# A change to a kernel

A Trainium2 kernel in raw Bass. Each change is traced through the code before it is run; then its result is given, and at the end why.

## The inputs

The reference program's inputs, by name, type and shape:

~~~text
x: float32 [16, 128, 512]
ctx_2048: float32 [16, 128, 512]
L0_xattn_w: float32 [512]
L0_xattn_u: float32 [512]
L0_ffn_gate_w: float32 [8, 512]
L0_ffn_expert_gate_w: float32 [8, 256, 512]
L0_ffn_expert_up_w: float32 [8, 256, 512]
L0_ffn_expert_down_w: float32 [8, 512, 256]
L0_ffn_shared_gate_w: float32 [1024, 512]
L0_ffn_shared_up_w: float32 [1024, 512]
L0_ffn_shared_down_w: float32 [512, 1024]
L0_ffn_shared_expert_gate_w: float32 [1, 512]
~~~

## The kernel

This version passes the check below. Parts that the changes do not touch are left out, as marked.

~~~python
from contextlib import ExitStack
import concourse.bass as bass
from concourse import mybir
F32, F16, I32, U32 = mybir.dt.float32, mybir.dt.float16, mybir.dt.int32, mybir.dt.uint32
ALU, ACT, AX = mybir.AluOpType, mybir.ActivationFunctionType, mybir.AxisListType
ds = bass.ds
P = 128
B, T, H = 16, 128, 512
E, IE, IS, TOPK = 8, 256, 1024, 2
HC = H // P
IC = IE // P
SU = IS // IE
NSLOT = (TOPK * B * T + E * (P - 1)) // P
GUW, DW = HC * 2 * IE, IC * H
UW = GUW + DW
LAG = 2
NX = LAG + 1
NB = 6
SPLIT0 = 1
XS = 1024.0
EPS = 1e-5
RN = E + 1
SHARED, ROUTER = E, E + 1
S_GU, S_D, TANH, KAPPA, YINV = range(5)
HI_LO = [(0, 0), (0, 1), (1, 0)]
# ... lines 26 to 39 stand in the diff
def span(ap, start, n):
    return ap[:, start:start + n] if isinstance(start, int) else ap[:, ds(start, n)]
def rows(dram, t):
    return dram[t * P:(t + 1) * P, :] if isinstance(t, int) else dram[ds(t * P, P), :]
SQUARED_IN = [2] + list(range(3, 2 * E - 2, 2))
def squares_of(i):
    return SQUARED_IN.index(i) if i in SQUARED_IN else None
# ... lines 47 to 50 left out
class Link:
    def __init__(self, eng, sem):
        self.eng, self.sem, self.n = eng, sem, 0
    def __call__(self, ins):
        self.n += 1
        ins.then_inc(self.sem, 1)
        self.eng.wait_ge(self.sem, self.n)
def build(nc, x, ctx_t, wu, wr, wgu, wd, out):
    ctx = ExitStack()
    with ctx:
        def sb(name, shape, dt=F32):
            return ctx.enter_context(nc.sbuf_tensor(name, shape, dt))
        def bank(name):
            return ctx.enter_context(nc.psum_tensor(name, [P, 512], F32))
        def sems(names):
            return [ctx.enter_context(nc.semaphore(n)) for n in names.split()]
# ... lines 67 to 69 left out
        wall = sb("wall", [P, SH0 + SU * UW])
        wall16 = wall[:, :].bitcast(F16)
        xt = sb("xt", [P, NX * 2 * H], F16)
        xb, cb = sb("xb", [P, NB * XW]), sb("cb", [P, 2 * H])
        kb, yb, xnb = sb("kb", [P, H]), sb("yb", [P, H]), sb("xnb", [P, H])
# ... lines 75 to 79 left out
        ident, ones, tri = sb("ident", [P, P]), sb("ones", [P, P]), sb("tri", [P, P])
        wkvc, wu_sb = sb("wkvc", [P, 8, HC]), sb("wu_sb", [P, 2 * HC])
        wr_raw, wr_hl = sb("wr_raw", [P, HC * RN]), sb("wr_hl", [P, 2, HC * RN], F16)
        st6, mv, nrm = sb("st6", [P, 2, 6]), sb("mv", [P, 2, 2]), sb("nrm", [P, 2, 4])
        mhalf, warm = sb("mhalf", [P, 1]), sb("warm", [P, 1])
        ssq, ssqe = sb("ssq", [P, 2 * SU]), sb("ssqe", [P, 4])
        scw, scf, sci = sb("scw", [P, 2]), sb("scf", [P, 10]), sb("sci", [P, 9], I32)
        scl = sb("scl", [P, (E + 2) * 5])
        lgt, mx8, ix8 = sb("lgt", [P, RN]), sb("mx8", [P, 8]), sb("ix8", [P, 8], U32)
        sg = sb("sg", [P, 1])
        lga, mxa, chosen = sb("lga", [P, B * E]), sb("mxa", [P, B]), sb("chosen", [P, TOPK])
        gate = sb("gate", [P, B])
        ones2, mask, pos2 = sb("ones2", [P, TOPK, E]), sb("mask", [P, E]), sb("pos2", [P, TOPK, E])
        starts, counts, pos = sb("starts", [P, E]), sb("counts", [P, E]), sb("pos", [P, E])
        posf = sb("posf", [P, TOPK])
        posi, toki, listi = sb("posi", [P, B * TOPK], I32), sb("toki", [P, B], I32), sb("listi", [P, 1], I32)
# ... lines 96 to 101 stand in the diff
        r_d, r_sum, r_inv = taken(B * E), taken(B), taken(B)
        r_cnt, r_tiles, r_end, r_off = taken(E).bitcast(I32), taken(E), taken(E), taken(E)
# ... lines 104 to 111 stand in the diff
        HT, DN = bank("HT"), bank("DN")
        small_ld, x_ld, c_ld, e_ld = sems("small_ld x_ld c_ld e_ld")
# ... lines 114 to 120 stand in the diff
        scans, nd, rcp, ymul, y_rdy, y_t, x1_rdy, stat2, agg2, norm2 = sems(
            "scans nd rcp ymul y_rdy y_t x1_rdy stat2 agg2 norm2")
        xn_rdy, xn_t, x_hi, x_lo, logits, lg_rdy, gate_tanh, top, gated = sems(
            "xn_rdy xn_t x_hi x_lo logits lg_rdy gate_tanh top gated")
# ... lines 125 to 134 stand in the diff
                return wall[:, WKV0 + ((t % 2) * 4 + r) * H:WKV0 + ((t % 2) * 4 + r + n) * H]
            return wall[:, ds((t % 2) * (4 * H) + (WKV0 + r * H), n * H)]
        def wkv_chunk(t, r, c):
            off = WKV0 + r * H + c * T
            if isinstance(t, int):
                return wall[:, (t % 2) * 4 * H + off:(t % 2) * 4 * H + off + T]
            return wall[:, ds((t % 2) * (4 * H) + off, T)]
        def part(buf, t):
            return buf[:, (t % 2) * H:(t % 2 + 1) * H] if isinstance(t, int) else buf[:, ds((t % 2) * H, H)]
        def xrow(t):
            return span(xb, (t % NB) * XW, H)
        def xt_row(t, lo):
            return span(xt, (t % NX) * (2 * H) + lo * H, H)
        def split(base, off, n):
            return wall16[:, 2 * base + off:2 * base + off + n] if isinstance(base, int) \
                else wall16[:, ds(base * 2 + off, n)]
        def gate_up(base, lo, c, n=1):
            return split(base, lo * GUW + c * 2 * IE, n * 2 * IE)
        def down(base, lo, c, n=1):
            return split(base, 2 * GUW + lo * DW + c * H, n * H)
        def scale(row, k):
            return span(scl, row * 5 + k, 1)
        def sh_base(s):
            return SH0 + s * UW
        def plain(eng, n):
            if not isinstance(n, int):
                eng.sem_inc(waited, 1)
        block = ctx.enter_context(nc.Block())
        @block.sync
        def _(sp):
            def load_x(t):
                wait_from(sp, out_st, (t - (NB - 1)) * 16)
                wait_from(sp, x_ld, t * 16)
                sp.dma_start(xrow(t), rows(x, t)).then_inc(x_ld, 16)
            def load_ctx(t):
                wait_from(sp, y_rdy, t - 1)
                wait_from(sp, c_ld, t * 16)
                sp.dma_start(part(cb, t), rows(ctx_t, t)).then_inc(c_ld, 16)
            def store_xn(t):
                sp.wait_ge(xn_rdy, t + 1)
                sp.dma_start(rows(xn_dram, t)[:, 0:H], xnb[:]).then_inc(xn_st, 16)
            def store_sum(j):
                sp.wait_ge(dn_free, j + 1)
                wait_from(sp, out_st, j * 16)
                sp.dma_start(rows(out, j), xrow(j)).then_inc(out_st, 16)
            def store_probs(k, first, last):
                sp.wait_ge(rt, PROBS * (k + 1))
                sp.dma_start(xn_dram[first * P:last * P, H:XW].rearrange("(t p) e -> p t e", p=P),
                             r_d[:, first * E:last * E].rearrange("p (t e) -> p t e", e=E)).then_inc(probs_st, 16)
            def load_expert(e):
                base = (e + 1) * UW
                wait_from(sp, e_ld, e * 32)
                if e >= 2:
                    sp.wait_ge(sh_gu_lo, SU)
                    sp.wait_ge(sh_d_lo, SU)
                src = (wgu[e], wd[e]) if isinstance(e, int) else tuple(
                    w[ds(e, 1), :, :].rearrange("a p n -> (a p) n") for w in (wgu, wd))
                sp.dma_start(span(wall, base, GUW), src[0]).then_inc(e_ld, 16)
                sp.dma_start(span(wall, base + GUW, DW), src[1]).then_inc(e_ld, 16)
            sp.dma_start(wu_sb[:], wu).then_inc(small_ld, 16)
            sp.dma_start(wr_raw[:], wr).then_inc(small_ld, 16)
            load_x(0)
            load_ctx(0)
            for s in range(SU):
                sp.dma_start(span(wall, (4 + s) * UW, GUW), wgu[E + s]).then_inc(sh_ld[s], 16)
                sp.dma_start(span(wall, (4 + s) * UW + GUW, DW), wd[E + s]).then_inc(sh_ld[s], 16)
                if s == 0:
                    load_x(1)
                    load_ctx(1)
# ... lines 204 to 210 stand in the diff
            load_expert(0)
            def turn(i, j, sq_e, hi_e, ws_e, lo_e):
                if 0 < i < B - 1:
                    load_ctx(i + 1)
                if i == 1:
                    load_expert(1)
# ... lines 217 to 227 left out
            sp.wait_ge(y_rdy, B)
            load_expert(E - 1)
            store_xn(B - 1)
            store_sum(B - LAG - 1)
            store_probs(1, PART, B)
            for j in range(B - LAG, B - 1):
# ... lines 234 to 241 stand in the diff
            link(pool.memset(ones[:], 1.0))
            link(pool.memset(ident[:], 0.0))
            link(pool.affine_select(out=ident[:], in_=ident[:], compare_op=ALU.not_equal, fill=1.0,
                                    base=0, pattern=[[-1, P]], channel_multiplier=1))
            link(pool.iota(decay[:], [[0, HC], [1, T]], base=0, channel_multiplier=0,
                           allow_small_or_imprecise_dtypes=True))
            for buf in (ssqe, ssq, scf, sci):
                link(pool.memset(buf[:], 0))
            link(pool.memset(mhalf[:], -0.5))
            assert link.n == CONSTS_FIRST
            def other_consts():
                link(pool.affine_select(out=tri[:], in_=ones[:], compare_op=ALU.is_gt, fill=0.0,
# ... lines 254 to 260 stand in the diff
                pool.memset(yb[:], 0.0).then_inc(ids_zero, 1)
                pool.iota(xnb[:, 0:P].bitcast(I32), [[1, P]], base=PADS, channel_multiplier=0).then_inc(ids_zero, 1)
            def norm(t, k, stats_rdy, steps, used):
                pool.wait_ge(stats_rdy, t + 1)
                wait_from(pool, used, t)
                nc.gpsimd.tensor_scalar(nrm[:, k, 0:1], mv[:, k, 1:2], EPS, None, ALU.add).then_inc(steps, 1)
                pool.wait_ge(steps, t * NORM_STEPS + 1)
                nc.gpsimd.tensor_tensor(nrm[:, k, 2:3], nrm[:, k, 0:1], mhalf[:], ALU.pow).then_inc(steps, 1)
                pool.wait_ge(steps, t * NORM_STEPS + 2)
                nc.gpsimd.tensor_scalar(nrm[:, k, 3:4], nrm[:, k, 2:3], mv[:, k, 0:1], -1.0, ALU.mult,
                                        ALU.mult).then_inc(steps, 1)
            def first_product(t):
                pool.wait_ge(c_ld, t * 16 + 16)
                pool.wait_ge(exps, t + 1)
                nc.gpsimd.tensor_tensor(wkv(t, 1), wkv(t, 0), part(cb, t), ALU.mult).then_inc(v1, 1)
            def second_product(t):
                nc.gpsimd.tensor_tensor(wkv(t, 3), wkv(t, 2), part(cb, t), ALU.mult).then_inc(v2, 1)
            def quotient(t):
                pool.wait_ge(rcp, t * HC + HC)
                wait_from(pool, y_t, t)
                if t == 0:
                    pool.wait_ge(ids_zst, ZEROS * 16)
                nc.gpsimd.tensor_tensor(yb[:], wkv(t, 3), wkv(t, 2), ALU.mult).then_inc(ymul, 1)
                pool.wait_ge(ymul, t + 1)
                nc.gpsimd.tensor_scalar(yb[:].rearrange("p (c t) -> p c t", t=T)[:, :, 0:1],
                                        part(cb, t).rearrange("p (c t) -> p c t", t=T)[:, :, 0:1], 1.0, None,
                                        ALU.mult).then_inc(y_rdy, 1)
# ... lines 288 to 297 left out
            def scales(k, row):
                base = 0 if isinstance(k, int) and k == 0 else k * SCALE_STEPS + 1
                TS, n = nc.gpsimd.tensor_scalar, 0
                def step(ins, wait=True):
# ... lines 302 to 304 left out
                    if wait:
                        pool.wait_ge(scale_step, base + n)
# ... lines 307 to 321 left out
            def scatter(t):
                if t == 0:
                    pool.wait_ge(ids_zst, ZEROS * 16)
                pool.wait_ge(listed, t * LIST_STEPS + LIST_STEPS)
                for k in range(t * TOPK, (t + 1) * TOPK):
                    pool.indirect_dma_start(ids_dram, bass.IndirectOffsetOnAxis(ap=posi[:, k:k + 1], axis=0),
                                            toki[:, t:t + 1], None).then_inc(scattered, 16)
            def shared_d_lo(s):
                raw, base = (4 + s) * UW, sh_base(s)
# ... lines 331 to 343 left out
            nc.gpsimd.tensor_scalar(scale(ROUTER, YINV), scale(ROUTER, TANH), 2.0, None,
                                    ALU.mult).then_inc(scale_step, 1)
# ... lines 346 to 352 left out
            def turn(i, j, sq_e, hi_e, ws_e, lo_e):
# ... lines 354 to 356 left out
                if i >= 3:
                    pool.wait_ge(masked, (i - 2) * 2)
# ... lines 359 to 385 left out
            expert_lo(E - 2, 1)
            expert_lo(E - 2, 2)
            for t in range(B - 3, B):
                scatter(t)
            pool.wait_ge(rt_pos, 1)
            pool.wait_ge(scattered, TOPK * B * 16)
# ... lines 392 to 422 stand in the diff
            def square(src, junk, n, out1):
                nc.scalar.activation(junk, src, ACT.Square, accum_out=out1).then_inc(sq, 1)
            act.wait_ge(consts, CONSTS_FIRST)
            nc.scalar.activation(warm[:], mhalf[:], ACT.Tanh).then_inc(tables_act, 1)
            act.wait_ge(tables, WKVC)
            nc.scalar.activation(wkvc[:, 6, :], wkvc[:, 5, :], ACT.Exp).then_inc(tables_act, 1)
            act.wait_ge(small_ld, 32)
            square(wr_raw[:], junk[:, 0:HC * RN], HC * RN, ssqe[:, 0:1])
            def first_norm(t):
                act.wait_ge(norm1, (t + 1) * NORM_STEPS)
                wait_from(act, k_t, t)
                nc.scalar.activation(kb[:], xrow(t), ACT.Identity, bias=nrm[:, 0, 3:4],
                                     scale=nrm[:, 0, 2:3]).then_inc(k_rdy, 1)
            def second_norm(t):
# ... lines 437 to 439 left out
                if isinstance(t, int) and t == 0:
                    act.wait_ge(ids_zst, ZEROS * 16)
                nc.scalar.activation(xnb[:], xrow(t), ACT.Identity, bias=nrm[:, 1, 3:4],
                                     scale=nrm[:, 1, 2:3]).then_inc(xn_rdy, 1)
# ... lines 444 to 449 left out
            def act_hi(t):
                act.wait_ge(xn_t, t + 1)
                if not isinstance(t, int) or t >= NX:
                    act.wait_ge(gu, (t - NX + 1) * SU)
                nc.scalar.activation(xt_row(t, 0), XT[:], ACT.Copy, scale=XS).then_inc(x_hi, 1)
            def router_out(t):
                act.wait_ge(logits, t + 1)
                wait_from(act, top, t * TOP_STEPS)
                nc.scalar.activation(lgt[:], LG[:, 0:RN], ACT.Copy, scale=scale(ROUTER, YINV)).then_inc(lg_rdy, 1)
                act.wait_ge(lg_rdy, t + 1)
                wait_from(act, gated, t * GATE_STEPS)
                nc.scalar.activation(sg[:], lgt[:, E:E + 1], ACT.Tanh, scale=0.5).then_inc(gate_tanh, 1)
            def probs_exp(k, first, last):
                act.wait_ge(rt, k * PROBS + 1)
                nc.scalar.activation(r_d[:, first * E:last * E], r_d[:, first * E:last * E], ACT.Exp).then_inc(rt_exp, 1)
            def unit_tanh(n, par, row):
# ... lines 466 to 468 left out
                nc.scalar.activation(th[par][:], GU[par][:, 0:IE], ACT.Tanh, scale=scale(row, TANH)).then_inc(tanh, 1)
# ... lines 470 to 479 left out
            def shared_gu_hi(s):
                act.wait_ge(scale_step, 2 * SCALE_STEPS + 1)
                nc.scalar.activation(gate_up(sh_base(s), 0, 0, HC), span(wall, (4 + s) * UW, GUW), ACT.Copy,
                                     scale=scale(SHARED, S_GU)).then_inc(sh_gu_hi, 1)
            def shared_d_split(s):
                raw = span(wall, (4 + s) * UW + GUW, DW)
                nc.scalar.activation(down(sh_base(s), 0, 0, IC), raw, ACT.Copy,
                                     scale=scale(SHARED, S_D)).then_inc(sh_d_hi, 1)
                act.wait_ge(sh_d_hi, s + 1)
                nc.scalar.activation(raw, raw, ACT.Copy, scale=scale(SHARED, S_D)).then_inc(sh_d_ws, 1)
            def expert_square(e, k):
# ... lines 491 to 493 left out
                act.wait_ge(sq, e * 3 + (2 * SU + 1 + k))
                n = GUW // 2
                square(span(wall, (e + 1) * UW + k * n, n), junk[:], n, ssqe[:, (0, 2, 1)[k]:(0, 2, 1)[k] + 1])
            def expert_piece(e, k):
# ... lines 498 to 502 left out
                if k < 3:
                    hi = split(e * UW, k * half, half) if k < 2 else down(e * UW, 0, 0, IC)
                    nc.scalar.activation(hi, raw, ACT.Copy, scale=scale(e, S_GU if k < 2 else S_D)).then_inc(w_hi, 1)
                else:
                    act.wait_ge(w_hi, e * 3 + (2 + k - 3))
                    nc.scalar.activation(raw, raw, ACT.Copy, scale=scale(e, S_GU if k < 5 else S_D)).then_inc(w_ws, 1)
# ... lines 509 to 518 left out
            nc.scalar.activation(wr_hl[:, 0, :], wr_raw[:], ACT.Copy, scale=scale(ROUTER, S_GU)).then_inc(w_hi, 1)
# ... lines 520 to 568 left out
            def gathered_hi(j, r):
                act.wait_ge(g_t, j + 1)
                wait_from(act, gu, N_EXP + j - 1)
                nc.scalar.activation(xe[r][:, 0:H], XT[:], ACT.Copy, scale=XS).then_inc(g_hi, 1)
# ... lines 573 to 599 left out
            unit_hi(n + 2, 0)
            gathered_hi(0, 0)
            unit_tanh(n + 3, 1, SHARED)
            def expert_unit(j, r, ahead=True):
                e = act.value_load(span(eidi[0:1, :], j, 1), min_val=0, max_val=E - 1)
                if ahead:
                    gathered_hi(j + 1, 1 - r)
# ... lines 607 to 618 stand in the diff
            def transposes(dst, src, n, done):
                for c in range(n):
                    ins = nc.tensor.transpose(dst[:, c * P:(c + 1) * P], src[:, c * P:(c + 1) * P], ident[:])
                ins.then_inc(done, 1)
            def keys_t(t):
                pe.wait_ge(k_rdy, t + 1)
                wait_from(pe, kp1, t)
                transposes(KT, kb, HC, k_t)
            def y_back(t):
                pe.wait_ge(y_rdy, t + 1)
                wait_from(pe, x1_rdy, t)
                transposes(YT, yb, HC, y_t)
# ... lines 631 to 646 left out
            def sum_squares(k, squares, routed):
# ... lines 648 to 650 left out
                if isinstance(k, int) and k == 1:
                    nc.tensor.matmul(LG[:, 0:2 * SU], ones[:], ssq[:], start=True, stop=True).then_inc(sq_sum, 1)
# ... lines 653 to 655 left out
            def ranks(t, routed=None):
                pe.wait_ge(masked, t * 2 + 2)
                pe.wait_ge(lg_rdy, t + 2 if routed is None else routed)
                nc.tensor.matmul(LG[:, 16:16 + E], tri[:], mask[:], start=True, stop=True)
                nc.tensor.matmul(LG[:, 16 + E:16 + 2 * E], ones[:], mask[:], start=True, stop=True).then_inc(ranked, 1)
# ... lines 661 to 670 left out
            def down_products(n, par, base, start, stop, sums):
                pe.wait_ge(h_lo, n + 1)
                if start:
                    wait_from(pe, dn_free, sums)
                for m in range(3 * IC):
                    c, (hp, wp) = m // 3, HI_LO[m % 3]
                    ins = nc.tensor.matmul(DN[:], hx[par][:, hp * IE + c * P:hp * IE + (c + 1) * P],
                                           down(base, wp, c), start=start and m == 0, stop=stop and m == 3 * IC - 1)
                ins.then_inc(dn, 1)
            def unit(n, par, lhs, base, before, between=None, beyond=None):
                wait_from(pe, h_rdy, n - 1)
                products(par, lhs, base, 0, 3)
                if between is not None:
                    between()
                products(par, lhs, base, 3, 6)
                if before is not None:
                    down_products(n - 2, par, *before)
                if not (isinstance(n, int) and n == 0):
                    hidden_t(n - 1, 1 - par)
                if beyond is not None:
                    beyond()
                products(par, lhs, base, 6, 3 * HC).then_inc(gu, 1)
            def shared_down(j, u):
                return sh_base(u), u == 0, u == SU - 1, j
            def shared_units(j, beside=lambda u: None, between={}, beyond={}):
                lhs = lambda xp, c: span(xt, (j % NX) * (2 * H) + (xp * H + c * P), P)
                pe.wait_ge(x_lo, j + 1)
                for u in range(SU):
                    if j == 0:
                        pe.wait_ge(sh_gu_lo, u + 1)
                    if u >= 2:
                        before = shared_down(j, u - 2)
                    else:
                        before = None if j == 0 else shared_down(j - 1, SU - 2 + u)
                    if before is not None and SU * j + u - 2 < SU:
                        pe.wait_ge(sh_d_lo, SU * j + u - 1)
                    unit(SU * j + u, u % 2, lhs, sh_base(u), before, between.get(u), beyond.get(u))
                    beside(u)
            pe.wait_ge(consts, CONSTS_FIRST)
# ... lines 710 to 712 left out
            pe.wait_ge(consts, CONSTS)
# ... lines 714 to 718 left out
            def turn(i, j, sq_e, hi_e, ws_e, lo_e):
                def beside(u):
                    if u == 0:
                        if i >= 4:
                            pe.wait_ge(listed, (i - 4) * LIST_STEPS + 2)
# ... lines 724 to 735 left out
            def gathered_t(j, r):
                pe.wait_ge(gather[r], 16 * (j // GATHERS + 1) if isinstance(j, int)
                           else ((j - r) // GATHERS) * 16 + 16)
                wait_from(pe, g_lo, j)
                transposes(XT, xg[r], HC, g_t)
            def listed_before(t):
                pe.wait_ge(listed, (t - 1) * LIST_STEPS + 2)
# ... lines 743 to 750 left out
            def last_of_mix(u):
# ... lines 752 to 757 left out
                if u == 3:
                    pe.wait_ge(listed, (B - 1) * LIST_STEPS + 2)
                    sum_squares(1 + E, 2 * SU + 1 + 3 * E, B)
            def last_steps(u):
                if u == 1:
                    pe.wait_ge(ids_f, 1)
                    nc.tensor.transpose(KT[:, 0:NSLOT], ids_float, ident[0:NSLOT, 0:NSLOT]).then_inc(ids_t, 1)
            shared_units(B - LAG, last_of_mix, between={0: third_last_ranks},
                         beyond={1: last_router, 2: last_ranks})
# ... lines 767 to 795 stand in the diff
            def grid(ap):
                return ap.rearrange("p (c t) -> p c t", t=T)
            def keys(t):
                dve.wait_ge(k_t, t + 1)
                wait_from(dve, ymul, t - 1)
                TT(wkv(t, 1), KT[:], growth[:], ALU.subtract).then_inc(kp1, 1)
            def scan_e(t):
                dve.wait_ge(c_ld, t * 16 + 16)
                dve.wait_ge(v1, t + 1)
                nc.vector.tensor_tensor_scan(wkv(t, 0), decay[:], wkv(t, 0), 0.0, ALU.mult, ALU.add).then_inc(scans, 1)
            def scan_ev(t):
                nc.vector.tensor_tensor_scan(wkv(t, 1), decay[:], wkv(t, 1), 0.0, ALU.mult, ALU.add).then_inc(scans, 1)
            def add_now(t):
                dve.wait_ge(scans, t * 2 + 2)
                dve.wait_ge(v2, t + 1)
                now, before = grid(wkv(t, 2, 2))[:, :, 1:T], grid(wkv(t, 0, 2))[:, :, 0:T - 1]
                TT(now, now, before, ALU.add).then_inc(nd, 1)
# ... lines 813 to 828 left out
            def residual_and_stats(t):
                dve.wait_ge(y_t, t + 1)
                TT(xrow(t), YT[:], xrow(t), ALU.add).then_inc(x1_rdy, 1)
# ... lines 832 to 834 left out
            def act_lo(t):
                dve.wait_ge(x_hi, t + 1)
                STT(xt_row(t, 1), XT[:], XS, xt_row(t, 0), ALU.mult, ALU.subtract).then_inc(x_lo, 1)
            def small_steps(t=None, l=None, k=None):
                TS, base = nc.vector.tensor_scalar, None if l is None else l * LIST_STEPS
# ... lines 840 to 852 left out
                if l is not None:
                    dve.wait_ge(ranked, l + 1)
                    TT(pos[:], counts[:], LG[:, 16:16 + E], ALU.add).then_inc(listed, 1)
# ... lines 856 to 858 left out
                if k is not None:
                    dve.wait_ge(sq_red, k + 1)
                    TS(sci[:, 0:2], scw[:].bitcast(I32), 23, None, ALU.logical_shift_right).then_inc(exponents, 1)
                if l is not None:
                    dve.wait_ge(listed, base + 1)
                    TT(counts[:], counts[:], LG[:, 16 + E:16 + 2 * E], ALU.add).then_inc(listed, 1)
                    TT(pos2[:], ones2[:], pos[:].unsqueeze(1).to_broadcast([P, TOPK, E]), ALU.mult).then_inc(listed, 1)
                if t is not None:
                    dve.wait_ge(gate_tanh, t + 1)
                    TS(span(gate, t, 1), sg[:], 1.0, half_y[:], ALU.add, ALU.mult).then_inc(gated, 1)
                if k is not None:
                    dve.wait_ge(exponents, k * 3 + 1)
                    TS(sci[:, 2:4], sci[:, 0:2], 1, None, ALU.add).then_inc(exponents, 1)
                if t is not None:
                    TS(span(lga, t * E, E), lgt[:, 0:E], 1.0, None, ALU.mult).then_inc(top, 1)
                    TS(span(mxa, t, 1), mx8[:, 0:1], 1.0, None, ALU.mult).then_inc(top, 1)
                if l is not None:
                    dve.wait_ge(listed, base + 3)
                    nc.vector.tensor_reduce(posf[:], pos2[:], AX.X, ALU.add).then_inc(listed, 1)
                if k is not None:
                    dve.wait_ge(exponents, k * 3 + 2)
                    TS(sci[:, 2:4], sci[:, 2:4], 1, None, ALU.logical_shift_right).then_inc(exponents, 1)
                if t is not None:
                    dve.wait_ge(top, t * TOP_STEPS + 2)
                    wait_from(dve, masked, t * 2)
                    TS(chosen[:], ix8[:, 0:TOPK], 1.0, None, ALU.mult).then_inc(top, 1)
                if l is not None:
                    dve.wait_ge(listed, base + 4)
                    TS(posi[:, l * TOPK:(l + 1) * TOPK], posf[:], 1.0, None, ALU.mult).then_inc(listed, 1)
            def choices(t):
                dve.wait_ge(top, t * TOP_STEPS + TOP_STEPS)
                wait_from(dve, listed, t * LIST_STEPS)
                TT(ones2[:], iota8[:].unsqueeze(1).to_broadcast([P, TOPK, E]),
                   chosen[:].unsqueeze(2).to_broadcast([P, TOPK, E]), ALU.is_equal).then_inc(masked, 1)
                dve.wait_ge(masked, t * 2 + 1)
                TT(mask[:], ones2[:, 0, :], ones2[:, 1, :], ALU.add).then_inc(masked, 1)
            def shared_gu_lo(s):
                base = sh_base(s)
                dve.wait_ge(sh_gu_hi, s + 1)
                STT(gate_up(base, 1, 0, HC), span(wall, (4 + s) * UW, GUW), scale(SHARED, S_GU),
                    gate_up(base, 0, 0, HC), ALU.mult, ALU.subtract).then_inc(sh_gu_lo, 1)
            def last_expert_lo(k):
# ... lines 901 to 905 left out
                else:
                    dve.wait_ge(w_hi, 1 + 3 * E)
                    STT(down(e * UW, 1, 0, IC), span(wall, (e + 1) * UW + GUW, DW), scale(e, S_D),
                        down(e * UW, 0, 0, IC), ALU.mult, ALU.subtract).then_inc(last_lo, 1)
            def hidden(n, par, row):
                dve.wait_ge(tanh, n + 1)
                STT(th[par][:], th[par][:], 1.0, GU[par][:, 0:IE], ALU.add, ALU.mult).then_inc(a1, 1)
                dve.wait_ge(a1, n + 1)
                wait_from(dve, h_t, n - 1)
                STT(hb[par][:], th[par][:], scale(row, KAPPA), GU[par][:, IE:2 * IE], ALU.mult,
                    ALU.mult).then_inc(h_rdy, 1)
            def hidden_lo(n, par):
                dve.wait_ge(h_hi, n + 1)
                TT(hx[par][:, IE:2 * IE], HT[:, 0:IE], hx[par][:, 0:IE], ALU.subtract).then_inc(h_lo, 1)
            def accumulate(j):
                dve.wait_ge(gated, j * GATE_STEPS + GATE_STEPS)
                dve.wait_ge(dn, j * SU + SU)
                STT(xrow(j), DN[:], span(gate, j, 1), xrow(j), ALU.mult, ALU.add).then_inc(dn_free, 1)
            first_stats(0)
            dve.wait_ge(consts, CONSTS_FIRST)
            dve.wait_ge(small_ld, 32)
            link = Link(dve, tables)
# ... lines 928 to 965 left out
            dve.wait_ge(consts, CONSTS)
            def turn(i, j, sq_e, hi_e, ws_e, lo_e):
# ... lines 968 to 1002 left out
                if i == 2:
                    dve.wait_ge(scale_step, 2 * SCALE_STEPS + 1)
                    nc.vector.tensor_scalar(half_y[:], scale(SHARED, YINV), 0.5, None, ALU.mult).then_inc(half_rdy, 1)
# ... lines 1006 to 1020 left out
            def probabilities(k, first, last):
                r3 = r_d[:, first * E:last * E].rearrange("p (t e) -> p t e", e=E)
                dve.wait_ge(rt_exp, k + 1)
# ... lines 1024 to 1028 left out
            def rows_of_lists():
                TS, step = nc.vector.tensor_scalar, tile_step
                dve.wait_ge(listed, LIST_STEPS * B)
                step(TT(r_one, counts[:], starts[:], ALU.subtract))
                step(TS(r_cnt, r_one, float(P - 1), None, ALU.add))
                step(TS(r_cnt, r_cnt, P.bit_length() - 1, None, ALU.logical_shift_right))
                step(nc.vector.tensor_copy(r_tiles, r_cnt))
                step(nc.vector.tensor_tensor_scan(r_end, ones[:, 0:E], r_tiles, 0.0, ALU.mult, ALU.add))
                step(TT(r_off, r_end, r_tiles, ALU.subtract))
                step(TS(r_one, r_end, iotap[:], None, ALU.is_le))
                step(nc.vector.tensor_reduce(r_of[:, 0:1], r_one, AX.X, ALU.add))
                step(TS(r_of[:, 0:1], r_of[:, 0:1], float(E - 1), None, ALU.min))
                step(TS(r_one, iota8[:], r_of[:, 0:1], None, ALU.is_equal))
                step(STT(r_row, iota8[:], float(B), r_off, ALU.mult, ALU.subtract))
                step(TT(r_row, r_row, r_one, ALU.mult))
                step(nc.vector.tensor_reduce(r_of[:, 1:2], r_row, AX.X, ALU.add))
                TS(listi[:], r_of[:, 1:2], iotap[:], float(LISTS), ALU.add, ALU.min).then_inc(rt_pos, 1)
            def experts_of_slots():
                step = tile_step
                step(TT(r_cmp.rearrange("p (j e) -> p j e", e=E), iotaj[:].unsqueeze(2).to_broadcast([P, NSLOT, E]),
# ... lines 1049 to 1054 stand in the diff
                STT(xe[r][:, H:2 * H], XT[:], XS, xe[r][:, 0:H], ALU.mult, ALU.subtract).then_inc(g_lo, 1)
            n = SU * (B - LAG)
            residual_and_stats(B - 1)
            small_steps(l=B - 3)
            hidden_lo(n - 1, 1)
            hidden(n, 0, SHARED)
# ... lines 1061 to 1065 left out
            hidden(n + 1, 1, SHARED)
# ... lines 1067 to 1070 left out
            hidden(n + 2, 0, SHARED)
            rows_of_lists()
            hidden_lo(n + 2, 0)
            hidden(n + 3, 1, SHARED)
            logits_off_max(PART, B)
            probabilities(1, PART, B)
            n = SU * (B - 1)
            small_steps(k=E + 1)
            hidden_lo(n - 1, 1)
            hidden(n, 0, SHARED)
            experts_of_slots()
            hidden_lo(n, 0)
            hidden(n + 1, 1, SHARED)
            accumulate(B - 2)
            dve.wait_ge(ids_ld, 16)
# ... lines 1086 to 1133 stand in the diff
    from concourse.bass_utils import run_bass_kernel_spmd
    def halves(gate, up):
        both = np.stack([gate.reshape(-1, IE, HC, P), up.reshape(-1, IE, HC, P)], axis=1)
        return both.transpose(0, 4, 3, 1, 2).reshape(-1, P, GUW)
    def downs(w):
        return w.reshape(-1, H, IC, P).transpose(0, 3, 2, 1).reshape(-1, P, DW)
    a = {n: np.asarray(v) for n, v in inputs.items()}
    ffn = {n[len("L0_ffn_"):]: v for n, v in a.items() if n.startswith("L0_ffn_")}
    wr = np.concatenate([ffn["gate_w"], ffn["shared_expert_gate_w"]], axis=0)
    arrays = {
        "x": a["x"].reshape(B * T, H),
        "ctx_t": a["ctx_2048"].reshape(B, T, HC, P).transpose(0, 3, 2, 1).reshape(B * P, HC * T),
        "wu": np.concatenate([a["L0_xattn_w"].reshape(HC, P).T, a["L0_xattn_u"].reshape(HC, P).T], axis=1),
        "wr": wr.reshape(RN, HC, P).transpose(2, 1, 0).reshape(P, HC * RN),
        "wgu": np.concatenate([halves(ffn["expert_gate_w"], ffn["expert_up_w"]),
                               halves(ffn["shared_gate_w"], ffn["shared_up_w"])], axis=0),
        "wd": np.concatenate([downs(ffn["expert_down_w"]),
                              downs(ffn["shared_down_w"].reshape(H, SU, IE).transpose(1, 0, 2))], axis=0),
    }
# ... lines 1153 to 1159 stand in the diff
~~~

## The check

Each version is built for the chip and then run in the instruction-level simulator with its race detector on. The run must end, and the outputs must be finite and agree with the reference within bounds. A version can fail by a data race, a semaphore race, a deadlock, NaN or inf, wrong values, a read of memory that it has not written, or a refusal by the build. The simulator fills memory that was never written with NaN and refuses most reads of bytes that still belong to an earlier tile. The race detector takes semaphore waits and drains, with what follows from them, as order. Queue order serves between TensorE's matmuls and transposes, except in the row-tile case below; on another engine it does not order a compute instruction's write after an earlier compute instruction's read, whatever the distance. It also counts as data races, when nothing orders them, two engines on one PSUM bank and 32-partition quadrant, reads included; two matmuls from different row tiles of one tiling mode into one bank and quadrant; and two Pool instructions in which different Q7 cores both read or both write the same 16 partitions, the cores being counted from each operand's start partition. A wait on an engine's compute instruction covers its earlier compute instructions. Most reads of SBUF or PSUM bytes last written under another tensor's name are refused, padding included.

## Change 1, to the kernel above

~~~diff
--- before.py
+++ after.py
@@ -26,14 +26,16 @@
 WKV0 = E * UW
 SH0 = WKV0 + 4 * 2 * H
 N_EXP = SU * B
-GATHERS = 4
+GATHERS = NB
+RESULTS = 4
 PADS = B * T
 LISTS = E * B
 XW = H + E
 TOP_STEPS, GATE_STEPS, NORM_STEPS, SCALE_STEPS = 5, 1, 3, 10
-CONSTS_FIRST, CONSTS, WKVC = 9, 16, 6
-LIST_STEPS, ZEROS, PROBS = 5, 5, 4
+CONSTS_FIRST, CONSTS, WKVC = 9, 18, 6
+LIST_STEPS, ZEROS, PROBS = 5, 8, 4
 PART = B - 3
+WAIT_STEPS = 5
 def wait_from(eng, sem, value):
     if not (isinstance(value, int) and value <= 0):
         eng.wait_ge(sem, value)
@@ -96,6 +98,8 @@
         eidi, idsi, wsl = sb("eidi", [P, NSLOT], I32), sb("idsi", [P, NSLOT], I32), sb("wsl", [P, NSLOT])
         iota8, iotaj, iotap = sb("iota8", [P, E]), sb("iotaj", [P, NSLOT]), sb("iotap", [P, 1])
         half_y = sb("half_y", [P, 1])
+        before_i, less_r = sb("before_i", [P, RESULTS * NSLOT], I32), sb("less_r", [P, RESULTS * NSLOT])
+        idsa, own_pads, pad_of = sb("idsa", [P, NSLOT], I32), sb("own_pads", [P, NSLOT + 1]), sb("pad_of", [P, NSLOT])
         def taken(n, at=[0]):
             at[0] += n
             return cb[:, at[0] - n:at[0]]
@@ -104,8 +108,8 @@
         r_cmp, r_eid, r_row, r_one, r_of = taken(NSLOT * E), taken(NSLOT), taken(E), taken(E), taken(2)
         ids_back, ids_float = yb[0:NSLOT, 0:P].bitcast(I32), yb[0:NSLOT, P:2 * P]
         late = [(B - NB + k) % NB for k in range(NB)]
-        xg = [xb[:, k * XW:(k + 1) * XW] for k in late[0:GATHERS]]
-        ye = [xb[:, k * XW:k * XW + H] for k in late[GATHERS:]]
+        xg = [xb[:, k * XW:(k + 1) * XW] for k in late]
+        ye = [wall[:, SH0 + r * H:SH0 + (r + 1) * H] for r in range(RESULTS)]
         xe = [kb[:, :].bitcast(F16), xnb[:, :].bitcast(F16)]
         KT, YT, XT, LG = bank("KT"), bank("YT"), bank("XT"), bank("LG")
         GU = [bank("GU0"), bank("GU1")]
@@ -114,7 +118,7 @@
         sh_ld = sems("sh_ld0 sh_ld1 sh_ld2 sh_ld3")
         sh_gu_hi, sh_gu_lo, sh_d_hi, sh_d_ws, sh_d_lo = sems("sh_gu_hi sh_gu_lo sh_d_hi sh_d_ws sh_d_lo")
         xn_st, out_st = sems("xn_st out_st")
-        added = sems("added_left added_right")
+        added, waits_rdy = sems("added0 added1 added2 added3"), sems("waits_rdy")[0]
         consts, tables, tables_act = sems("consts tables tables_act")
         stat1, agg1, norm1, k_rdy, k_t, kp1, exps, v1, v2 = sems(
             "stat1 agg1 norm1 k_rdy k_t kp1 exps v1 v2")
@@ -125,10 +129,10 @@
         gu, tanh, a1, h_rdy, h_t, h_hi, h_lo, dn, dn_free = sems("gu tanh a1 h_rdy h_t h_hi h_lo dn dn_free")
         sq, sq_sum, sq_red, exponents, scale_step, w_hi, w_ws, w_lo = sems(
             "sq sq_sum sq_red exponents scale_step w_hi w_ws w_lo")
-        masked, ranked, listed, scattered, probs_st, weighed, rt, rt_exp, rt_tiles, rt_pos = sems(
-            "masked ranked listed scattered probs_st weighed rt rt_exp rt_tiles rt_pos")
+        masked, ranked, listed, scattered, probs_st, weighed, rt, rt_exp, rt_tiles, rt_pos, pads_rdy = sems(
+            "masked ranked listed scattered probs_st weighed rt rt_exp rt_tiles rt_pos pads_rdy")
         ids_zero, ids_zst, ids_ld, ids_f, ids_t, ids_rdy = sems("ids_zero ids_zst ids_ld ids_f ids_t ids_rdy")
-        gather = sems("gather0 gather1 gather2 gather3")
+        gather = sems("gather0 gather1 gather2 gather3 gather4 gather5")
         g_t, g_hi, g_lo, wr_lo, last_lo, half_rdy, waited = sems("g_t g_hi g_lo wr_lo last_lo half_rdy waited")
         def wkv(t, r, n=1):
             if isinstance(t, int):
@@ -204,7 +208,8 @@
             sp.wait_ge(ids_zero, 2)
             sp.dma_start(xn_dram[PADS:PADS + P, 0:H], yb[:]).then_inc(ids_zst, 16)
             sp.dma_start(xn_dram[PADS:PADS + P, H:XW], yb[:, 0:E]).then_inc(ids_zst, 16)
-            sp.dma_start(out[PADS:PADS + P, :], yb[:]).then_inc(ids_zst, 16)
+            for r in range(RESULTS):
+                sp.dma_start(out[PADS + r * P:PADS + (r + 1) * P, :], yb[:]).then_inc(ids_zst, 16)
             load_x(2)
             sp.dma_start(ids_tiles[0:LISTS, :], xnb[:, 0:P].bitcast(I32)).then_inc(ids_zst, 16)
             sp.dma_start(ids_tiles[LISTS:LISTS + 1, :], xnb[0:1, 0:P].bitcast(I32)).then_inc(ids_zst, 16)
@@ -234,8 +239,8 @@
                 store_sum(j)
             store_sum(B - 1)
             sp.wait_ge(out_st, 16 * B)
-            for h in range(2):
-                sp.wait_ge(added[h], 16 * NSLOT)
+            for r in range(RESULTS):
+                sp.wait_ge(added[r], 16 * ((NSLOT + RESULTS - 1 - r) // RESULTS))
         @block.gpsimd
         def _(pool):
             link = Link(pool, consts)
@@ -254,7 +259,9 @@
                                         base=0, pattern=[[1, P]], channel_multiplier=-1))
                 link(pool.iota(toki[:], [[P, B]], base=0, channel_multiplier=1))
                 for buf, pattern, channel in ((iota8, [[1, E]], 0), (iotaj, [[1, NSLOT]], 0), (iotap, [[0, 1]], 1),
-                                              (starts, [[B * T, E]], 0), (counts, [[B * T, E]], 0)):
+                                              (starts, [[B * T, E]], 0), (counts, [[B * T, E]], 0),
+                                              (own_pads, [[0, (NSLOT + 1) // RESULTS], [P, RESULTS]], 0),
+                                              (less_r, [[1, RESULTS], [0, NSLOT]], 0)):
                     link(pool.iota(buf[:], pattern, base=0, channel_multiplier=channel,
                                    allow_small_or_imprecise_dtypes=True))
                 assert link.n == CONSTS
@@ -392,31 +399,40 @@
             pool.indirect_dma_start(ids_back, None, ids_tiles,
                                     bass.IndirectOffsetOnAxis(ap=listi[0:NSLOT, 0:1], axis=0)).then_inc(ids_ld, 16)
             scales(E + 1, E - 1)
-            pool.wait_ge(ids_rdy, 1)
+            pool.wait_ge(ids_rdy, 2)
             pool.wait_ge(xn_st, 16 * B)
             pool.wait_ge(probs_st, 32)
-            pool.wait_ge(out_st, 16 * (B - 2))
             def gather_tile(j):
                 r = j % GATHERS
-                if j >= GATHERS:
+                if j < GATHERS:
+                    pool.wait_ge(out_st, 16 * (B - GATHERS + j + 1))
+                else:
                     pool.wait_ge(gather[r], j // GATHERS * 16)
-                wait_from(pool, weighed, j - GATHERS + 1)
+                    pool.wait_ge(weighed, j - GATHERS + 1)
                 pool.indirect_dma_start(xg[r], None, xn_dram, bass.IndirectOffsetOnAxis(ap=idsi[:, j:j + 1], axis=0)
                                         ).then_inc(gather[r], 16)
             def add_rows(j):
                 pool.wait_ge(dn_free, j + (B + 1))
-                for h in range(2):
-                    wait_from(pool, added[h], j * 16)
-                    pool.indirect_dma_start(out, bass.IndirectOffsetOnAxis(ap=idsi[:, j:j + 1], axis=0),
-                                            ye[j % 2][:, h * (H // 2):(h + 1) * (H // 2)], None,
-                                            element_offset=h * (H // 2), compute_op=ALU.add).then_inc(added[h], 16)
-            for j in range(GATHERS + 1):
+                if j == 0:
+                    pool.wait_ge(out_st, 16 * B)
+                if j == RESULTS:
+                    pool.wait_ge(waits_rdy, WAIT_STEPS)
+                for r in range(min(j, RESULTS)):
+                    if j < RESULTS:
+                        pool.wait_ge(added[r], 16)
+                    else:
+                        earlier = pool.value_load(before_i[0:1, r * NSLOT + j:r * NSLOT + j + 1],
+                                                  min_val=16, max_val=16 * ((NSLOT + RESULTS - 1) // RESULTS))
+                        pool.wait_ge(added[r], earlier)
+                        plain(pool, earlier)
+                pool.indirect_dma_start(out, bass.IndirectOffsetOnAxis(ap=idsa[:, j:j + 1], axis=0), ye[j % RESULTS],
+                                        None, compute_op=ALU.add).then_inc(added[j % RESULTS], 16)
+            for j in range(GATHERS):
                 gather_tile(j)
-            pool.wait_ge(out_st, 16 * B)
-            for j in range(GATHERS + 1, NSLOT):
+            for j in range(GATHERS, NSLOT):
                 gather_tile(j)
-                add_rows(j - (GATHERS + 1))
-            for j in range(NSLOT - (GATHERS + 1), NSLOT):
+                add_rows(j - GATHERS)
+            for j in range(NSLOT - GATHERS, NSLOT):
                 add_rows(j)
         @block.scalar
         def _(act):
@@ -607,12 +623,8 @@
                 unit_hi(N_EXP + j - 1, (N_EXP + 1 + r) % 2)
                 unit_tanh(N_EXP + j, (N_EXP + r) % 2, e)
             act.wait_ge(rt_pos, 3)
-            expert_unit(0, 0)
-            with act.Fori(0, (NSLOT - 3) // 2) as m:
-                expert_unit(m * 2 + 1, 1)
-                expert_unit(m * 2 + 2, 0)
-            expert_unit(NSLOT - 2, 1)
-            expert_unit(NSLOT - 1, 0, ahead=False)
+            for j in range(NSLOT):
+                expert_unit(j, j % 2, ahead=j < NSLOT - 1)
             unit_hi(N_EXP + NSLOT - 1, 0)
         @block.tensor
         def _(pe):
@@ -767,29 +779,28 @@
             shared_units(B - LAG + 1, last_steps, beyond={3: lambda: gathered_t(0, 0)})
             def expert_of(j):
                 return pe.value_load(span(eidi[0:1, :], j, 1), min_val=0, max_val=E - 1) * UW
-            def expert_unit(j, r, ahead=True):
-                base = expert_of(j)
-                if isinstance(j, int) and j < 2:
-                    before = shared_down(B - 1, SU - 2 + j)
-                else:
-                    before = (expert_of(j - 2), True, True, j + (B - 2))
+            base_of = []
+            def next_slot(j):
+                base_of.append(expert_of(j))
+                if j > 0:
+                    gathered_t(j, j % GATHERS)
+            def expert_unit(j, ahead=True):
+                r = j % 2
+                if j == 4:
+                    pe.wait_ge(last_lo, 1)
+                before = shared_down(B - 1, SU - 2 + j) if j < 2 else (base_of[j - 2], True, True, j + (B - 2))
                 pe.wait_ge(g_lo, j + 1)
-                unit(N_EXP + j, r % 2, lambda xp, c: xe[r % 2][:, xp * H + c * P:xp * H + (c + 1) * P], base, before,
-                     (lambda: gathered_t(j + 1, (r + 1) % GATHERS)) if ahead else None)
+                unit(N_EXP + j, r, lambda xp, c: xe[r][:, xp * H + c * P:xp * H + (c + 1) * P], base_of[j], before,
+                     (lambda: next_slot(j + 1)) if ahead else None)
             pe.wait_ge(w_lo, E - 1)
             pe.wait_ge(rt_pos, 3)
-            for j in range(GATHERS):
-                expert_unit(j, j)
-            pe.wait_ge(last_lo, 1)
-            with pe.Fori(1, (NSLOT - GATHERS) // GATHERS + 1) as m:
-                for r in range(GATHERS):
-                    expert_unit(m * GATHERS + r, r)
-            for j in range(NSLOT // GATHERS * GATHERS, NSLOT):
-                expert_unit(j, j % GATHERS, ahead=j < NSLOT - 1)
+            next_slot(0)
+            for j in range(NSLOT):
+                expert_unit(j, ahead=j < NSLOT - 1)
             n = N_EXP + NSLOT
-            down_products(n - 2, n % 2, expert_of(NSLOT - 2), True, True, B + NSLOT - 2)
+            down_products(n - 2, n % 2, base_of[NSLOT - 2], True, True, B + NSLOT - 2)
             hidden_t(n - 1, (n - 1) % 2)
-            down_products(n - 1, (n - 1) % 2, expert_of(NSLOT - 1), True, True, B + NSLOT - 1)
+            down_products(n - 1, (n - 1) % 2, base_of[NSLOT - 1], True, True, B + NSLOT - 1)
         @block.vector
         def _(dve):
             TT, STT = nc.vector.tensor_tensor, nc.vector.scalar_tensor_tensor
@@ -1049,6 +1060,21 @@
                         r_end.unsqueeze(1).to_broadcast([P, NSLOT, E]), ALU.is_ge))
                 step(nc.vector.tensor_reduce(r_eid, r_cmp.rearrange("p (j e) -> p j e", e=E), AX.X, ALU.add))
                 nc.vector.tensor_scalar(eidi[:], r_eid, float(E - 1), None, ALU.min).then_inc(rt_pos, 2)
+                cmp = r_cmp.rearrange("p (j e) -> p j e", e=E)
+                TT(pad_of[:], cmp[:, :, E - 1], own_pads[:, 0:NSLOT], ALU.mult).then_inc(pads_rdy, 1)
+            def earlier_adds():
+                TS, wait_step = nc.vector.tensor_scalar, Link(dve, waits_rdy)
+                cmp = r_cmp.rearrange("p (j e) -> p j e", e=E)
+                dve.wait_ge(pads_rdy, 1)
+                dve.wait_ge(rt_pos, 3)
+                wait_step(TT(cmp, cmp, r_end.unsqueeze(1).to_broadcast([P, NSLOT, E]), ALU.mult))
+                wait_step(nc.vector.tensor_reduce(r_eid, cmp, AX.X, ALU.max))
+                wait_step(TT(before_i[:, :].rearrange("p (r j) -> p r j", r=RESULTS),
+                             r_eid.unsqueeze(1).to_broadcast([P, RESULTS, NSLOT]),
+                             less_r[:, :].rearrange("p (r j) -> p r j", r=RESULTS), ALU.add))
+                wait_step(TS(before_i[:], before_i[:], RESULTS.bit_length() - 1, None, ALU.logical_shift_right))
+                wait_step(TS(before_i[:], before_i[:], 16.0, 16.0, ALU.mult, ALU.max))
+                assert wait_step.n == WAIT_STEPS
             turns(turn, LAG)
             def gathered_lo(j, r):
                 dve.wait_ge(g_hi, j + 1)
@@ -1086,48 +1112,43 @@
             nc.vector.tensor_copy(ids_float, ids_back).then_inc(ids_f, 1)
             dve.wait_ge(ids_t, 1)
             nc.vector.tensor_copy(idsi[:], KT[:, 0:NSLOT]).then_inc(ids_rdy, 1)
+            dve.wait_ge(pads_rdy, 1)
+            TT(idsa[:], KT[:, 0:NSLOT], pad_of[:], ALU.add).then_inc(ids_rdy, 1)
             hidden_lo(n + 1, 1)
             hidden(n + 2, 0, SHARED)
+            earlier_adds()
             hidden_lo(n + 2, 0)
             gathered_lo(0, 0)
             hidden(n + 3, 1, SHARED)
-            def expert_rows(j, r):
-                e = dve.value_load(span(eidi[0:1, :], j, 1), min_val=0, max_val=E - 1)
-                if isinstance(j, int) and j < 2:
-                    dve.wait_ge(out_st, 16 * B)
-                else:
-                    for h in range(2):
-                        dve.wait_ge(added[h], j * 16 - 16)
+            expert_at = []
+            def expert_rows(j):
+                if j >= RESULTS:
+                    dve.wait_ge(added[j % RESULTS], 16 * (j // RESULTS))
                 dve.wait_ge(weighed, j + 1)
                 dve.wait_ge(dn, j + (N_EXP + 1))
-                nc.vector.tensor_scalar(ye[r], DN[:], scale(e, YINV), span(wsl, j, 1), ALU.mult,
+                nc.vector.tensor_scalar(ye[j % RESULTS], DN[:], scale(expert_at[j], YINV), span(wsl, j, 1), ALU.mult,
                                         ALU.mult).then_inc(dn_free, 1)
-            def expert_unit(j, q, ahead=True):
-                r = q % 2
-                e = dve.value_load(span(eidi[0:1, :], j, 1), min_val=0, max_val=E - 1)
+            def expert_unit(j, ahead=True):
+                r = j % 2
+                expert_at.append(dve.value_load(span(eidi[0:1, :], j, 1), min_val=0, max_val=E - 1))
                 if ahead:
                     gathered_lo(j + 1, 1 - r)
                 hidden_lo(N_EXP + j - 1, 1 - r)
-                nc.vector.tensor_scalar(span(wsl, j, 1), span(xg[q], e + H, 1), 1.0, None,
-                                            ALU.mult).then_inc(weighed, 1)
-                if isinstance(j, int) and j == 1:
+                nc.vector.tensor_scalar(span(wsl, j, 1), span(xg[j % GATHERS], expert_at[j] + H, 1), 1.0, None,
+                                        ALU.mult).then_inc(weighed, 1)
+                if j == 1:
                     accumulate(B - 1)
-                if not (isinstance(j, int) and j < 2):
-                    expert_rows(j - 2, r)
-                hidden(N_EXP + j, r, e)
+                if j >= 2:
+                    expert_rows(j - 2)
+                hidden(N_EXP + j, r, expert_at[j])
             dve.wait_ge(rt_pos, 3)
-            for j in range(GATHERS):
-                expert_unit(j, j)
+            for j in range(NSLOT):
+                expert_unit(j, ahead=j < NSLOT - 1)
                 if 0 < j < 3:
                     last_expert_lo(j - 1)
-            with dve.Fori(1, (NSLOT - GATHERS) // GATHERS + 1) as m:
-                for q in range(GATHERS):
-                    expert_unit(m * GATHERS + q, q)
-            for j in range(NSLOT // GATHERS * GATHERS, NSLOT):
-                expert_unit(j, j % GATHERS, ahead=j < NSLOT - 1)
-            expert_rows(NSLOT - 2, NSLOT % 2)
+            expert_rows(NSLOT - 2)
             hidden_lo(N_EXP + NSLOT - 1, 0)
-            expert_rows(NSLOT - 1, (NSLOT - 1) % 2)
+            expert_rows(NSLOT - 1)
 def kernel(**inputs):
     import numpy as np
     from concourse import bacc
@@ -1153,7 +1174,7 @@
     arrays = {n: np.ascontiguousarray(v) for n, v in arrays.items()}
     nc = bacc.Bacc("TRN2", target_bir_lowering=False, num_devices=1)
     aps = {n: nc.dram_tensor(n, v.shape, F32, kind="ExternalInput").ap() for n, v in arrays.items()}
-    out = nc.dram_tensor("out", (B * T + P, H), F32, kind="ExternalOutput").ap()
+    out = nc.dram_tensor("out", (B * T + RESULTS * P, H), F32, kind="ExternalOutput").ap()
     build(nc, **aps, out=out)
     r = run_bass_kernel_spmd(nc, [arrays], core_ids=[0])
     return r.results[0]["out"][:B * T].reshape(B, T, H)
~~~

### Trace

1. Hunks, in order.
   - Constants: GATHERS 4 to 6, new RESULTS = 4, CONSTS 18, ZEROS 8, WAIT_STEPS 5.
   - Buffers: `before_i`, `less_r`, `idsa`, `own_pads`, `pad_of`. `xg` takes all six `xb` slots, and `ye` moves to `wall` at SH0.
   - Semaphores: four `added`, `waits_rdy`, `pads_rdy`, six `gather`.
   - SP: four pad-zeroing DMAs and a final wait per `added[r]`.
   - Pool constants: iotas for `own_pads` and `less_r`.
   - Pool tail: new `gather_tile` and `add_rows`, the latter with waits read from `before_i`.
   - ACT, PE, DVE: the expert loops are unrolled, and values are kept in `base_of` and `expert_at`.
   - DVE: `pad_of`, `earlier_adds`, `idsa`; `expert_rows` uses a ring of four.
   - `out` grows to B*T + 4*P rows.

2. Counts. NSLOT = (4096 + 8*127)//128 = 5112//128 = 39. Two iotas are added, so CONSTS 16 + 2 = 18. `out` zeroing goes from one DMA to four, so ZEROS 5 + 3 = 8. `own_pads` is 40 wide and its pattern is 10 x 4 = 40. `less_r` is 156 wide and its pattern is 4 x 39 = 156. `earlier_adds` has five `wait_step` calls, which equals WAIT_STEPS. The SP tail waits for (42 - r)//4 adds: 10, 10, 10, 9, total 39. All agree.

3. Do the gathers overwrite live `xb` slots? `late` = [4, 5, 0, 1, 2, 3], so gather j for j < 6 uses the slot of row tile 10 + j. It waits `out_st` at 16*(11 + j), the store of tile 10 + j; for j = 5 that is 256. The store of tile 15 needs `accumulate(B - 1)`, done by DVE in unit 1, which needs only gathers 0 to 2. Pool issued those earlier. For j >= 6, `pool.wait_ge(weighed, j - GATHERS + 1)` covers the reader of slot j - 6. This closes.

4. Does `ye` collide in `wall`? UW = 3072, WKV0 = 8*UW, SH0 = WKV0 + 4096. The four results cover SH0 to SH0 + 2048, which is the gate/up part (GUW = 2048) of shared unit 0. Expert 7 raw data occupies 8*UW to 8*UW + 3072, below SH0. PE last reads that gate/up part in unit 60. `expert_rows(0)` waits `dn` at 65, which follows it on the TensorE, whose matmuls complete in program order by the Trainium skill's TensorE page. This closes.

5. Is the result ring ordered? `expert_rows(j)` waits `added[j % 4]` at 16*(j//4), the full count for slot j - 4. One ring has at most one add in flight, so the shared-semaphore hazard of the skill's DMA page does not arise there. Pool order is gather j + 2, which needs `weighed` at j - 3, then add j - 4. DVE passes both before it reaches that wait, so no cycle forms here.

6. Pad ids. `pad_of` = cmp[:, :, 7] * own_pads is nonzero only for slots beyond the last used tile. The largest row is 2048 + 127 + 384 = 2559, inside 2560. `idsa` is written by DVE after `pads_rdy`, and Pool waits `ids_rdy` at 2 before use. This closes.

7. What must `before_i` hold? Two experts may share a token, so an add for slot j must follow all adds of slots below n, where n is the first slot of j's expert. On ring r those slots number (n + 3 - r)//4. `cmp * r_end` followed by max over E gives exactly n, the largest tile end not above j.

8. What does it hold? The iota is `(less_r, [[1, RESULTS], [0, NSLOT]], 0)` with `base=0`, so block r of `less_r` is r, not 3 - r. The TT adds it to n, and the shift is by `RESULTS.bit_length() - 1` = 2. Block r therefore holds 16*max(1, (n + r)//4). Could the reader reverse the index? It reads `before_i[0:1, r * NSLOT + j:...]` and waits `added[r]`, so block r goes to ring r. Nothing reverses it.

9. Trips by hand.
   - j = 0 to 3: waits of 16 on rings 0 to j - 1, all issued. Fine.
   - j = 4 with n = 0: each value is 16, and all four rings have one add. Fine.
   - n = 4: (4 + r)//4 = 1 for every ring. Fine.
   - n = 5, j = 5: rings 0, 1 and 2 give 5//4, 6//4, 7//4 = 1, and ring 3 gives 8//4 = 2, so `added[3]` must reach 32. Ring 3 has received only slot 3; its second add is slot 7, which Pool issues after slot 5. Only Pool issues these adds, so the wait never ends.
   - n = 6, j = 6: ring 2 gives 8//4 = 2, yet only slot 2 has gone on it; slot 6 is the one waiting for itself.
   - n = 7, j = 7: ring 3 gives 10//4 = 2, yet only slot 3 has gone. It also stalls.
   - A middle case, n = j = 17: ring 3 asks 20//4 = 5 while slots 3, 7, 11 and 15 make 4.

   So every expert start at slot 4 or above that is not a multiple of 4 blocks Pool.

10. Can the data avoid it? 4096 assignments over 8 experts average 512, or four full tiles. An expert with 513 to 640 rows takes five tiles, and one with 384 or fewer takes at most three. To avoid a bad start, the cumulative tile counts would all have to be multiples of 4, the used total included if it is below 39. For a later pad slot, n is that total, and the same formula applies. Routing from ordinary inputs practically never gives that.

11. Does the under-wait race first? With n = 5, ring 0 needs (5 + 3)//4 = 2 (slots 0 and 4) but is asked for 1. An add could overlap slot 4's accumulate, which the skill's DMA page says loses updates. However, the same `add_rows(5)` then waits ring 3 at 32 before its DMA is issued. The stall precedes the racing access. Starts below 4 use the fixed waits for slots j < 4. For slots 4 and above of an expert that starts at 1, 2 or 3, the max gives at least 16 on each ring, all of it already issued.

12. Remaining places. `value_load` bounds 16 and 160 hold, since (39 + 3)//4 = 10. `before_i[0:1, ...]` is read after `waits_rdy` at 5. The TT writing int32 from integral fp32 values is exact at this size. PE's `last_lo` wait at j = 4 relies on `last_expert_lo` in lines partly left out; DVE still calls it at j = 1 and 2. `base_of[j - 2]` keeps only short-lived values.

13. Weighing. The transposed ring term in `less_r` makes Pool wait for adds that it has not yet issued itself. This holds on every schedule once an expert begins at a slot of 4 or more that is not a multiple of 4. DVE then stalls on `added`, and SP never finishes its final waits. The possible race of step 11 lies behind that stall. The forecast is a hang in the simulator.

Verdict before the run: it deadlocks (chance of passing: 4 in 100).

### Result

The version deadlocked.

~~~text
DeadlockException: Deadlock detected!
simulate(): machine quiescent with 7 timeline(s) still parked — deadlock:
  Core 0: PL waits for an instruction of its own.
  Core 0: PL is stuck at I-1230 (EventSemaphore, just before kernel.py:428): added3 (Sem118) is 16 and must be >= 32. PL I-1339 (DMACopy, kernel.py:428) would add 16, but comes 44 instructions after this wait, on the same engine; 7 more instructions would add to it.
  Core 0: DVE is stuck at I-13642 (TensorScalarPtr, kernel.py:1081): g_hi (Sem192) is 12 and must be >= 13. ACT I-4185 (Activation, kernel.py:588) would add 1, but comes 1 instruction after I-4184, where ACT is stuck; 26 more instructions would add to it.
  Core 0: SP is stuck at I-279 (EventSemaphore, just after kernel.py:183): added0 (Sem115) is 32 and must be >= 160. PL I-1392 (DMACopy, kernel.py:428) would add 16, but comes 65 instructions after I-1230, where PL is stuck; 7 more instructions would add to it.
  Core 0: ACT is stuck at I-4184 (EventSemaphore, just before kernel.py:588): g_t (Sem191) is 12 and must be >= 13. PE I-8377 (Matmult, kernel.py:633) would add 1, but comes 4 instructions after I-8373, where PE is stuck; 26 more instructions would add to it.
  Core 0: PE is stuck at I-8373 (EventSemaphore, just before kernel.py:633): gather0 (Sem185) is 32 and must be >= 48. PL I-1238 (DMACopy, kernel.py:412) would add 16, but comes 5 instructions after I-1230, where PL is stuck; 4 more instructions would add to it.
~~~

## Trying a fix

Step 9 found this fault with n = 5, j = 5: PL waits for `added3` at 32 while it is 16, and its own I-1339 comes 44 instructions later. Ring r needs (n + 3 - r)//4, which block 3 - r holds, so the read must take that block.

~~~diff
--- before.py
+++ after.py
@@ -422,5 +422,6 @@
                         pool.wait_ge(added[r], 16)
                     else:
-                        earlier = pool.value_load(before_i[0:1, r * NSLOT + j:r * NSLOT + j + 1],
+                        at = (RESULTS - 1 - r) * NSLOT + j
+                        earlier = pool.value_load(before_i[0:1, at:at + 1],
                                                   min_val=16, max_val=16 * ((NSLOT + RESULTS - 1) // RESULTS))
                         pool.wait_ge(added[r], earlier)
~~~

Ring r now waits for exactly the adds of slots below n, all issued earlier, so Pool cannot wait for itself, and the missing wait on ring 0 is restored. Values stay within 16 and 160, and the greatest index is 155. The remaining risk is a fault behind the stall: adds of one expert now overlap on `out`, relying on distinct rows, and the pad slots had not been reached. Ring reuse stays ordered through DVE. Chance of passing: 83 in 100.

The patched version passed the check.

The run confirms that the mirrored read ends the stall, and also that any pad slots and the overlapping adds of one expert pass the check; the patched version was not run on a chip. It cures the fault and gives up no overlap that the change sought. The forecast's "exactly the adds of slots below n" is false where that count is 0: the floor of 16 still waits for one add, already issued.

## Why change 1 failed

The rule comes from the code and the message: a wait that only an increment issued later on the same queue can meet never ends. Before the change `wait_from(pool, added[h], j * 16)` asked only for adds that Pool had already issued, whatever the routing. A chip would hang too (not run); the Trainium skill's page on debugging hangs lists unsatisfiable semaphore waits as a cause.

The trace in hindsight. The forecast was right. Steps 8 and 9 decided it, and the n = 5, j = 5 trip names the very wait reported.

Step 10 is false: "the cumulative tile counts would all have to be multiples of 4". Counts of 1, 2 and 3 are harmless as well, since (3 + 3)//4 = 1, as step 11 itself finds.

Step 13 is false: "DVE then stalls on `added`". DVE parks on `g_hi`, 12 against 13, because `gathered_lo(12)` precedes `expert_rows(9)` in unit 11.

Step 11's short wait, ring 0 asked for 1 instead of 2, is real in the failing version and absent from the patched version. The `last_lo` check in step 12 rested partly on left-out lines.

To carry over. When waits over a ring of semaphores are computed from data, evaluate the count for every ring at a start that is above the ring size and not a multiple of it, and compare it with the adds the same queue has already issued.
